# A change to a kernel

A Trainium2 kernel in raw Bass for eight cores. Each change is traced through the code before it is run; then its result is given, and at the end why.

## The inputs

From the reference program:

~~~python
kernel_name = 'mk_adj_preln_d2_adj_r2_b9fc50'
~~~

The reference program's inputs, by name, type and shape, before any split over the cores:

~~~text
x: float32 [8, 1024, 128]
adj: float32 [8, 1024, 1024]
L0_gnn_fc_w: float32 [128, 1024]
L0_gnn_fc_b: float32 [1024]
L0_gnn_q_w: float32 [128, 1]
L0_gnn_q_b: float32 [1]
L0_gnn_k_w: float32 [128, 1]
L0_gnn_k_b: float32 [1]
L0_gnn_fp_w: float32 [1024, 128]
L0_gnn_fp_b: float32 [128]
L1_gnn_w_se: float32 [3, 128]
L1_gnn_b_se: float32 [3]
L1_gnn_conv1_w: float32 [128, 128, 1]
L1_gnn_bn1_g: float32 [128]
L1_gnn_bn1_b: float32 [128]
L1_gnn_bn1_m: float32 [128]
L1_gnn_bn1_v: float32 [128]
L1_gnn_conv2_w: float32 [128, 128, 17]
L1_gnn_bn2_g: float32 [128]
L1_gnn_bn2_b: float32 [128]
L1_gnn_bn2_m: float32 [128]
L1_gnn_bn2_v: float32 [128]
L1_gnn_w_msg: float32 [128, 128]
L1_gnn_b_msg: float32 [128]
L1_gnn_w_ih: float32 [384, 256]
L1_gnn_b_ih: float32 [384]
L1_gnn_w_hh: float32 [384, 128]
L1_gnn_b_hh: float32 [384]
~~~

## The kernel

This version passes the check below. Parts that the changes do not touch are left out, as marked.

~~~python
import math
from contextlib import ExitStack
import numpy as np
import concourse.bass as bass
from concourse import mybir
F32 = mybir.dt.float32
F32R = mybir.dt.float32r
ALU = mybir.AluOpType
ACT = mybir.ActivationFunctionType
AX = mybir.AxisListType
CORES = 8
P = 128
N, D, H, S = 1024, 128, 8, 3
T = N // P
HALF = N // 2
QUARTER = N // 4
W = D + 1
TAPS = 17
PAD = TAPS // 2
EPS = 1e-5
SLOPE = 0.01
HALF_C = math.exp(30.0)
HALF_SPAN = (1.0 - SLOPE) / 2
WARM_UP = (18, 4)
RING = 16
R_ROWS = 2
PARTS = ((0, 5), (5, T))
FIRST_PARTS = ((0, T // 2), (T // 2, T))
JOBS = [(0, *part) for part in FIRST_PARTS] + [(h, 0, T) for h in range(1, H - 2)] + [(h, *part) for part in PARTS for h in (H - 2, H - 1)]
JOB_OF_HEAD = [[job[0] for job in JOBS].index(h) for h in range(H)]
JOBS_DONE = (len(JOBS) - 2, len(JOBS))
ROWS_PROD, ROWS_SQ_N, ROWS_SQ_M = (0, 4), (32, 2), (64, 2)
FEATURES = 96
SIDE_ROWS = 4 * S + 4
Q_HI, Q_LO = 4 * S + 2, 4 * S + 3
SIDE = 32
MSG_COLS = D + S
MSG_GROUPS = (((0, 3, 0), (3, 5, 1)), ((5, 8, 2),))
VEC = {}
# ... lines 40 to 44 left out
VEC_COLS = _at
VEC_FIRST = VEC["fp_b"][0]
KQ = 2 * H
KQ_WIDE = P // 2
LATE = {"w_msg": (0, D), "conv1": (D, 2 * D), "w_dist": (2 * D, 2 * D + FEATURES),
        "w_hh": (2 * D + FEATURES, 2 * D + FEATURES + 3 * D)}
LATE_COLS = 2 * D + FEATURES + 3 * D
RAW_COLS = TAPS * D + 6 * D
def build(nc, x, adj_t_in, fc_t_in, fp_in, vecs_in, late_in, raw_in, out, r_dram):
    with ExitStack() as ctx:
        def sb(name, shape, dt=F32):
            return ctx.enter_context(nc.sbuf_tensor(name, shape, dt))
        def sem(name):
            return ctx.enter_context(nc.semaphore(name))
        with nc.sbuf_tensor("ring", [P, RING, N], F32) as ring, nc.sbuf_tensor("adj_t", [P, T, N], F32) as adj_t, \
                nc.sbuf_tensor("x_in", [P, T, D], F32) as x_in, nc.sbuf_tensor("h0", [P, T, D], F32) as h0:
# ... lines 61 to 69 left out
        with nc.sbuf_tensor("values0", [P, T, W], F32) as values0, nc.sbuf_tensor("values1", [P, T, W], F32) as values1:
# ... lines 71 to 73 left out
        with nc.sbuf_tensor("values2", [P, T, W], F32) as values2, nc.sbuf_tensor("values3", [P, T, W], F32) as values3:
            pass
        dist_l, dist_r = sb("dist_l", [P, T * W], F32R)[:, 0:N], sb("dist_r", [P, T * W], F32R)[:, 0:N]
        values += [values2, values3]
        with nc.sbuf_tensor("r_row0", [P, N], F32) as r_row0:
            pass
        feat = sb("feat", [P, 4 * SIDE, T], F32R)
# ... lines 81 to 109 left out
        with nc.sbuf_tensor("fc_t", [P, H, D], F32) as fc_t, nc.sbuf_tensor("fp", [P, H, D], F32) as fp:
# ... lines 111 to 151 left out
        def vec(name):
            return vecs[:, VEC[name][0]:VEC[name][1]]
        ident, bn = vec("ident"), vec("bn").rearrange("p (l v) -> p l v", l=2)
        b_gate_in = vec("b_gate").rearrange("p (s g) -> p s g", s=2)
        b_dist, dist_scale, minus_lo = vec("b_dist"), vec("dist_scale"), vec("minus_lo")
        w_msg, conv1_w, w_dist, w_hh = (late[:, a:b] for a, b in (LATE["w_msg"], LATE["conv1"], LATE["w_dist"],
                                                                 LATE["w_hh"]))
        banks = ctx.enter_context(nc.psum_tensor("banks", [P, 8, HALF], F32))
        def bank_pair(i):
            return banks[:, i:i + 2, :].rearrange("p c n -> p (c n)")
        o_ps = [banks[:, 0:3, :], banks[:, 3:6, :]]
        slot_b = bank_pair(6)
        q0_ps = bank_pair(1)
        w_kq_ps, bias_ps = banks[:, 5, :].rearrange("p (h c) -> p h c", h=H), banks[:, 4, 0:H]
        w_first_ps = banks[:, 0, 0:2 * D]
        kt_ps, km_ps = banks[0:H, 0, 2 * P:3 * P], banks[:, 0, 3 * P:3 * P + H]
        kqv_ps = banks[:, 3:6, 0:3 * (KQ + D)].rearrange("p b (k c) -> p b k c", k=3)
        rt_ps = banks[0:H * T, 5, 3 * P:4 * P]
        w_rest_ps, bout_ps = slot_b[:, 0:(H - 2) * D], slot_b[:, (H - 2) * D:(H - 1) * D]
        b_coord_ps = slot_b[:, (H - 1) * D:(H - 1) * D + S]
        h1_turn_ps = [banks[:, 6:8, :].rearrange("p c n -> p (c n)")[:, 0:5 * P], banks[:, 0, 0:3 * P]]
        conv1_ps, turned_ps = bank_pair(4), bank_pair(1)
        msg_banks = [banks[:, b, 0:3 * MSG_COLS].rearrange("p (k c) -> p k c", k=3) for b in (6, 7, 1)]
        conv2_ps = [banks[:, 3, :], banks[:, 0, :]]
        dist_ps = [bank_pair(1), bank_pair(4)]
        x1_turn_ps, nmp_ps = bank_pair(6), bank_pair(6)
        gate_h_ps, gate_r_ps = bank_pair(1), bank_pair(4)
        gate_n_ps = [banks[:, 0, :], banks[:, 3, :]]
        gate_z_pieces = [(slice(0, HALF), banks[:, 6, :]), (slice(HALF, HALF + QUARTER), banks[:, 7, 0:QUARTER]),
                         (slice(HALF + QUARTER, N), banks[:, 1, 0:QUARTER])]
        def first_values(t):
            return kqv_ps[:, t // 3, t % 3, KQ:]
        def o_block(j, i):
            return o_ps[j % 2][:, i // 3, (i % 3) * W:(i % 3 + 1) * W]
        x_loaded = [sem(f"x_loaded{i}") for i in range(2)]
# ... lines 187 to 197 left out
        bn_step, bias_ready = sem("bn_step"), sem("bias_ready")
# ... lines 199 to 215 left out
        rden_ready, head_added, y_ready = sem("rden_ready"), sem("head_added"), sem("y_ready")
        x_half_ready, y_tanh_ready, x1_ready = sem("x_half_ready"), sem("y_tanh_ready"), sem("x1_ready")
        h1_turned, h1_t_ready = sem("h1_turned"), sem("h1_t_ready")
        h1_biased_ready = sem("h1_biased_ready")
        x1_turned, x1_t_ready = sem("x1_turned"), sem("x1_t_ready")
        w_msg_dist_ready, b_diag_ready, b_coord_product = sem("w_msg_dist_ready"), sem("b_diag_ready"), sem("b_coord_product")
        b_msg_dist_ready, feat_clear = sem("b_msg_dist_ready"), sem("feat_clear")
        feat_lo_ready = sem("feat_lo_ready")
        squares_ready, sq_ready, feat_hi_ready, feat_ready = sem("squares_ready"), sem("sq_ready"), sem("feat_hi_ready"), sem("feat_ready")
        feat_turned, dist_ready = sem("feat_turned"), sem("dist_ready")
        conv1_product, conv_raw_ready = sem("conv1_product"), sem("conv_raw_ready")
        conv_filled, conv_hi_ready, conv_lo_ready = sem("conv_filled"), sem("conv_hi_ready"), sem("conv_lo_ready")
        msg_product, msg_added, msg_ready = sem("msg_product"), sem("msg_added"), sem("msg_ready")
# ... lines 229 to 242 left out
        out_stored = [sem(f"out_stored{i}") for i in range(3)]
        def block(buf, t):
            return buf[:, t * P:(t + 1) * P]
        def half(buf, i):
            return buf[:, i * HALF:(i + 1) * HALF]
        def tile_slot(j, t):
            return (T * j + t) % RING
        def token_columns(part):
            return slice(PARTS[part][0] * P, PARTS[part][1] * P)
        def pieces(part):
            a, b = PARTS[part][0] * P, PARTS[part][1] * P
            cuts = [a] + [c for c in (HALF,) if a < c < b] + [b]
            return [slice(c, d) for c, d in zip(cuts, cuts[1:])]
        LN_PARTS = (((0, 4), (4, T)), PARTS)
        LATE_TAPS = 4
        def values_done(h, t):
            if h < 2:
                return T * h + t + 1
            return T * 2 * (h // 2) + T * (t // (T // 2)) + 2 * (t % (T // 2)) + h % 2 + 1
        blk = ctx.enter_context(nc.Block())
        def load_x(eng, part):
            span = slice(*LN_PARTS[0][part])
            eng.dma_start(x_in[:, span, :], x[:, span, :]).then_inc(x_loaded[part], 16)
        @blk.sync
        def _(sp):
            load_x(sp, 0)
            sp.dma_start(vecs[:, 0:VEC_FIRST], vecs_in[:, 0:VEC_FIRST]).then_inc(vecs_loaded[0], 16)
# ... lines 270 to 283 left out
            for i, (cols, _) in enumerate(gate_z_pieces):
                sp.wait_ge(out_ready, i + 1)
                sp.dma_start(out[:, cols], out_t[:, cols]).then_inc(out_stored[i], 16)
            for i in range(len(gate_z_pieces)):
                sp.wait_ge(out_stored[i], 16)
        @blk.gpsimd
        def _(pool):
            pool.memset(ones[:, :], 1.0).then_inc(consts_ready, 1)
            pool.memset(minus_half[:, :], -0.5).then_inc(consts_ready, 1)
            def rstd(layer, part):
                s, span = ln[layer], slice(*LN_PARTS[layer][part])
                pool.wait_ge(s["s_mv"], part + 1)
                pool.tensor_scalar(s["var"][:, span], s["mv"][:, span, 1], EPS, None, ALU.add).then_inc(s["s_var"], 1)
                pool.wait_ge(s["s_var"], part + 1)
                pool.tensor_tensor(s["rstd"][:, span], s["var"][:, span], minus_half[:, span], ALU.pow)\
                    .then_inc(s["s_rstd"], 1)
# ... lines 300 to 309 left out
            pool.tensor_copy(w_msg_dist[:, 0:D], w_msg)
            pool.tensor_copy(w_msg_dist[:, D:MSG_COLS], w_dist[:, 0:S]).then_inc(w_msg_dist_ready, 1)
            rstd(1, 0)
            pool.wait_ge(tile_filled, T * JOBS_DONE[0])
            pool.wait_ge(tile_filled, T * len(JOBS))
            pool.tensor_scalar(feat[:, :, :], ones[:, 0:T][:, None, :].to_broadcast([P, 4 * SIDE, T]), 0.0, None, ALU.mult)\
# ... lines 316 to 320 left out
            rstd(1, 1)
            pool.wait_ge(h1_t_ready, 2)
            pool.tensor_copy(h1_hi[:, 0:N], h1_t[:, :]).then_inc(h1_hi_ready, 1)
            pool.wait_ge(h1_hi_ready, 1)
            pool.tensor_tensor(h1_lo[:, 0:N], h1_t[:, :], h1_hi[:, 0:N].bitcast(F32), ALU.subtract).then_inc(h1_split, 1)
        @blk.tensor
        def _(pe):
# ... lines 328 to 332 left out
            def turn_h0(part):
                pe.wait_ge(ln[0]["s_out"], part + 1)
                pe.wait_ge(h0_act_ready, part + 1)
                for t in range(*LN_PARTS[0][part]):
                    last = pe.transpose(block(slot_b, t), h0[:, t, :], ident)
                last.then_inc(h0_turned, 1)
            def score_bias():
                pe.wait_ge(kq_sum_rep_ready, 1)
                pe.matmul(bias_ps, kq_sum_rep[:, :], vec("fcb"), start=True, stop=True).then_inc(bias_product, 1)
            def first_value_weights():
                pe.wait_ge(fp_loaded, 16)
                for h in range(2):
                    last = pe.matmul(block(w_first_ps, h), fc_t[:, h, :], fp[:, h, :], start=True, stop=True)
                last.then_inc(w_product, 1)
            def other_value_weights():
                pe.wait_ge(values_ready, 2 * T)
                for h in range(2, H):
                    last = pe.matmul(block(w_rest_ps, h - 2), fc_t[:, h, :], fp[:, h, :], start=True, stop=True)
                last.then_inc(w_product, 1)
            def scores_and_values(t):
                last = pe.matmul(kqv_ps[:, t // 3, t % 3, :], block(h0_t, t), w_all[:, 0:KQ + D], start=True, stop=True)
                if t in (5, T - 1):
                    last.then_inc(k_scored, 1)
            def head_values(h):
                for t in range(T):
                    last = pe.matmul(block(slot_b, t), block(h0_t, t), w_val[:, h, :], start=True, stop=True)
                    if t % (T // 2) == T // 2 - 1:
                        last.then_inc(z_ready, 1)
            def pair_values(k):
                pe.wait_ge(values_ready, T * (k + 2))
                pe.wait_ge(h0_split, 1)
                pe.wait_ge(w_val_split, 1)
                cols = slice(k // 2 * 2 * D, (k // 2 + 1) * 2 * D)
                for i in range(T // 2):
                    t = k % 2 * (T // 2) + i
                    slot = slot_b[:, i * 2 * D:(i + 1) * 2 * D]
                    pe.matmul(slot, block(h0_hi, t), w_val_hi[:, cols], start=True, stop=False)
                    pe.matmul(slot, block(h0_hi, t), w_val_lo[:, cols], start=False, stop=False)
                    last = pe.matmul(slot, block(h0_lo, t), w_val_hi[:, cols], start=False, stop=True)
                last.then_inc(z_ready, 1)
            def spread_q0(i):
                cols = slice(i * N // 4, (i + 1) * N // 4)
                pe.matmul(q0_ps[:, cols], wq_rep[:, :], h0_t[:, cols], start=True, stop=True).then_inc(q0_product, 1)
            pe.wait_ge(vecs_loaded[0], 16)
            pe.wait_ge(fc_loaded, 16)
# ... lines 378 to 393 left out
            pe.wait_ge(k_part_ready, 1)
            pe.transpose(kt_ps, k_part[:, :], ident).then_inc(k_part_turned, 1)
            spread_q0(1)
            pe.wait_ge(k_diag_ready, 1)
# ... lines 398 to 401 left out
            def turn_query_rows():
                pe.wait_ge(r_col_ready, 1)
                pe.wait_ge(values_ready, T)
                pe.matmul(rt_ps, r_col[:, :, :].rearrange("p h t -> p (h t)"), ident, start=True, stop=True)\
                  .then_inc(r_turned, 1)
            def output_bias():
                pe.wait_ge(fp_acc_ready, H)
                pe.wait_ge(vecs_loaded[1], 16)
                pe.wait_ge(values_ready, T * 5)
                pe.matmul(bout_ps, ones[:, :], fp_acc[:, :], start=True, stop=False)
                pe.matmul(bout_ps, ident, vec("fp_b"), start=False, stop=True)
                pe.wait_ge(b_diag_ready, 1)
                pe.matmul(b_coord_ps, ones[0:S, :], b_dist_diag[:, :], start=True, stop=True).then_inc(bout_product, 1)
            def turn_h1(part):
                pe.wait_ge(ln[1]["s_out"], part + 1)
                if part == 0:
                    pe.wait_ge(values_ready, T * H)
                a, b = PARTS[part]
                for t in range(a, b):
                    last = pe.transpose(block(h1_turn_ps[part], t - a), h1[:, t, :], ident)
                last.then_inc(h1_turned, 1)
            def attend(j, side):
                h, first, end = JOBS[j]
                if j >= 2:
                    pe.wait_ge(head_added, j - 1)
                for t in range(T):
                    pe.wait_ge(values_ready, values_done(h, T - 1 if j == 1 else t))
                    pe.wait_ge(tile_filled, T * j + t + 1)
                    for work in side.get(t, ()):
                        work()
                    scores = ring[:, tile_slot(j, t), :]
                    for i in range(end - first):
                        last = pe.matmul(o_block(j, i), block(scores, first + i), values[h % 4][:, t, :],
                                         start=(t == 0 and i % 3 == 0), stop=(t == T - 1), skip_group_check=True)
                    last.then_inc(tile_used, 1)
            for j in range(len(JOBS)):
                h = JOBS[j][0]
                if h == 0:
                    attend(j, {4: [turn_query_rows]} if j == 0 else {1: [other_value_weights]})
                    continue
                if h == 1:
                    pe.wait_ge(r_turned_read, 1)
                if h == 4:
                    pe.wait_ge(b_out_ready, 1)
                if j == JOB_OF_HEAD[h] and h < H - 1:
                    pair_values(h - 1)
                attend(j, {5: [output_bias]} if h == 3 else {T - 2: [lambda: turn_h1(0)]} if j == len(JOBS) - 1 else {})
            def project(ps, w, part, rows, done):
                for cols in pieces(part):
                    last = pe.matmul(ps[0:rows, cols], w, h1_t[:, cols], start=True, stop=True)
                last.then_inc(done, 1)
            def messages(part):
                for a, b, g in MSG_GROUPS[part]:
                    for t in range(a, b):
                        last = pe.matmul(msg_banks[g][:, t - a, :], block(h1_t, t), w_msg_dist[:, :], start=True, stop=True)
                    last.then_inc(msg_product, 1)
            def project_part(part):
                pe.wait_ge(h1_t_ready, part + 1)
                if part == 0:
                    pe.wait_ge(head_added, JOBS_DONE[0])
                    pe.wait_ge(w_msg_dist_ready, 1)
                    project(conv1_ps, conv1_w, part, P, conv1_product)
                    messages(part)
                else:
                    pe.wait_ge(b_msg_dist_ready, 2)
                    messages(part)
                    pe.wait_ge(conv_hi_ready, 1)
                    project(conv1_ps, conv1_w, part, P, conv1_product)
            def turn_features():
                pe.wait_ge(feat_clear, 2)
                pe.wait_ge(feat_ready, 2)
                pe.wait_ge(msg_added, 3)
                for t in range(T):
                    last = pe.transpose(block(turned_ps, t), feat.bitcast(F32)[:, :, t], ident)
                last.then_inc(feat_turned, 1)
            def convolve(i, side):
                for k in range(TAPS):
                    for work in side.get(k, ()):
                        work()
                    at = slice(i * HALF + k, i * HALF + k + HALF)
                    for n, (w, v) in enumerate(((conv2_hi, conv_hi), (conv2_lo, conv_hi), (conv2_hi, conv_lo))):
                        if n == 2 and i == 0 and k < LATE_TAPS:
                            continue
                        last = pe.matmul(conv2_ps[i], w[:, k, :], v[:, at], start=(k == 0 and n == 0),
                                         stop=(k == TAPS - 1 and n == 2))
                    if i == 0 and k == LATE_TAPS - 1:
                        pe.wait_ge(conv_lo_ready, 1)
                        for k_late in range(LATE_TAPS):
                            pe.matmul(conv2_ps[i], conv2_hi[:, k_late, :], conv_lo[:, k_late:k_late + HALF],
                                      start=False, stop=False, skip_group_check=True)
                last.then_inc(conv2_product, 1)
            def turn_x1():
                pe.wait_ge(msg_added, 3)
                for t in range(T):
                    last = pe.transpose(block(x1_turn_ps, t), x1[:, t, :], ident)
                last.then_inc(x1_turned, 1)
            def distances(m):
                if m == 0:
                    pe.wait_ge(dist_ready, 2)
                elif m == 1:
                    pe.wait_ge(conv_hi_ready, 2)
                else:
                    pe.wait_ge(kern_ready, m - 1)
                for i in range(2):
                    rows = slice(i * SIDE, i * SIDE + SIDE_ROWS)
                    last = pe.matmul(half(dist_ps[m % 2], i), block(dist_l, m)[rows, :], half(dist_r, i)[rows, :],
                                     start=True, stop=True)
                last.then_inc(dist_product, 1)
            def pass_messages(m):
                if m == 0:
                    pe.wait_ge(msg_split, 1)
                    pe.wait_ge(x1_t_ready, 1)
                pe.wait_ge(kern_split, m + 1)
                terms = ((msg_hi, kern_hi), (msg_lo, kern_hi), (msg_hi, kern_lo))
                for i in range(2):
                    for n, (sent, tiles) in enumerate(terms):
                        last = pe.matmul(half(nmp_ps, i), sent[:, m, :], half(tiles[m], i), start=(m == 0 and n == 0),
                                         stop=(m == T - 1 and n == len(terms) - 1), skip_group_check=True)
                if m == T - 1:
                    last.then_inc(nmp_product, 1)
            def from_in(g, i):
                hi, lo = ((x_conv_hi, x_conv_lo), (nmp_hi, nmp_lo))[i]
                w_hi, w_lo = w_ih_hi[:, i, g * D:(g + 1) * D], w_ih_lo[:, i, g * D:(g + 1) * D]
                return [(w_hi, hi), (w_hi, lo), (w_lo, hi)]
            def gate(slots, early, late_terms, done, by_halves=False):
                for first, group in ((True, early), (False, late_terms)):
                    if not first and group:
                        pe.wait_ge(nmp_ready, 2)
                    for i in range(2):
                        for n, (w, v) in enumerate(group):
                            ends = n == len(group) - 1 and (not first or not late_terms)
                            last = pe.matmul(slots[i], w, half(v, i), start=(first and n == 0), stop=ends,
                                             skip_group_check=True)
                        if group is (late_terms or early) and (by_halves or i == 1):
                            last.then_inc(done, 1)
            def hidden(g):
                w_hi, w_lo = w_hh_hi[:, g * D:(g + 1) * D], w_hh_lo[:, g * D:(g + 1) * D]
                return [(w_hi, h1_hi), (w_hi, h1_lo), (w_lo, h1_hi)]
            def halves(slot):
                return [half(slot, 0), half(slot, 1)]
            pe.wait_ge(late_loaded, 16)
            project_part(0)
            pe.wait_ge(conv_filled, 1)
            pe.wait_ge(split_ready, 2)
            pe.wait_ge(pads_ready, 1)
            pe.wait_ge(head_added, JOBS_DONE[1])
            convolve(0, {5: [lambda: turn_h1(1)], 8: [lambda: project_part(1)], 13: [turn_features]})
            turn_x1()
            pe.wait_ge(conv_lo_ready, 2)
            convolve(1, {2 * m + 2: [lambda m=m: distances(m)] for m in range(T)})
            for m in range(T):
                pass_messages(m)
            pe.wait_ge(kern_ready, T)
            pe.wait_ge(w_hh_split, 1)
            pe.wait_ge(h1_split, 1)
            gate(halves(gate_h_ps), hidden(2), [], gate_h_product)
            pe.wait_ge(x_conv_ready, 2)
            gate(halves(gate_r_ps), hidden(0) + from_in(0, 0), from_in(0, 1), gate_r_product, by_halves=True)
            gate(gate_n_ps, from_in(2, 0), from_in(2, 1), gate_n_product, by_halves=True)
            for i, (cols, slot) in enumerate(gate_z_pieces):
                if i == 2:
                    pe.wait_ge(gh_ready, 1)
                terms = hidden(1) + from_in(1, 0) + from_in(1, 1)
                for n, (w, v) in enumerate(terms):
                    last = pe.matmul(slot, w, v[:, cols], start=(n == 0), stop=(n == len(terms) - 1))
                last.then_inc(gate_z_product, 1)
        @blk.scalar
        def _(act):
            def copy(dst, src):
                return act.activation(dst, src, ACT.Copy)
            load_x(act, 1)
            for part, (a, b) in enumerate(LN_PARTS[0]):
                act.wait_ge(ln_shift_ready, part + 1)
                for t in range((a + b) // 2, b):
# ... lines 576 to 578 left out
            act.wait_ge(kq_product, 1)
            copy(w_kq.rearrange("p (i h) -> p h i", i=2), w_kq_ps[:, :, 0:2]).then_inc(w_kq_ready, 1)
            act.wait_ge(h0_turned, 1)
            act.activation(half(h0_t, 0), half(slot_b, 0), ACT.Relu).then_inc(h0_t_ready[0], 1)
            act.wait_ge(w_product, 1)
            copy(w_val[:, 0:2, :].rearrange("p h d -> p (h d)"), w_first_ps).then_inc(w_val_ready, 1)
            act.wait_ge(q0_ready, 1)
            act.activation(half(r_row[0], 0), half(r_row[0], 0), ACT.Exp, scale=-HALF_SPAN).then_inc(r0_half_ready, 1)
# ... lines 587 to 592 left out
            def scale_values(h):
                for t in range(T):
                    if h > 0 and t % (T // 2) == 0:
                        act.wait_ge(z_ready, 2 * (h - 1) + t // (T // 2) + 1)
                    if t == 0:
                        copy(values[h][:, :, D:W], v_col[:, :, h:h + 1])
                    act.activation(values[h][:, t, 0:D], first_values(t) if h == 0 else block(slot_b, t), ACT.Copy,
                                   scale=v_col[:, t, h:h + 1]).then_inc(values_ready, 1)
            def scale_pair(k):
                act.wait_ge(z_ready, 2 + k + 1)
                heads = (k // 2 * 2 + 2, k // 2 * 2 + 3)
                if k % 2 == 0:
                    for h in heads:
                        copy(values[h % 4][:, :, D:W], v_col[:, :, h:h + 1])
                for i in range(T // 2):
                    t = k % 2 * (T // 2) + i
                    for h in heads:
                        act.activation(values[h % 4][:, t, 0:D], slot_b[:, (2 * i + h % 2) * D:(2 * i + h % 2 + 1) * D],
                                       ACT.Copy, scale=v_col[:, t, h:h + 1]).then_inc(values_ready, 1)
            def query_rows():
                act.wait_ge(q_ready, 1)
                act.activation(r_col[:, :, :], r_col[:, :, :], ACT.Exp, scale=-HALF_SPAN).then_inc(r_half_ready, 1)
                act.wait_ge(r_half_ready, 1)
                act.activation(r_col[:, :, :], r_col[:, :, :], ACT.Square, scale=HALF_C).then_inc(r_col_ready, 1)
            def store_query_rows():
                act.wait_ge(r_turned, 1)
                copy(r_turned_sb[:, :], rt_ps).then_inc(r_turned_read, 1)
                act.wait_ge(r_turned_read, 1)
                act.dma_start(r_dram.rearrange("h (t n) -> (h t) n", t=T), r_turned_sb[:, :]).then_inc(r_stored, 16)
# ... lines 622 to 626 left out
            scale_values(1)
            copy(h0_hi, h0_t[:, :]).then_inc(h0_hi_ready, 1)
            for k in range(-1, H - 2):
                if k >= 0:
                    scale_pair(k)
                else:
# ... lines 633 to 635 left out
                    act.wait_ge(w_product, 2)
                    copy(w_val_hi, w_rest_ps).then_inc(w_val_hi_ready, 1)
                if k == 2:
                    act.wait_ge(bout_product, 1)
                    copy(b_msg_dist[:, D:MSG_COLS], b_coord_ps).then_inc(b_msg_dist_ready, 1)
                    copy(b_out[:, :], bout_ps).then_inc(b_out_ready, 1)
                    act.wait_ge(raw_loaded, 16)
                    copy(conv2_hi[:, :, :].rearrange("p k o -> p (k o)"), taps_raw).then_inc(split_hi_ready, 1)
                elif k == 3:
                    copy(w_ih_hi[:, :, :].rearrange("p i n -> p (i n)"), ih_raw).then_inc(split_hi_ready, 1)
                    act.wait_ge(late_loaded, 16)
                    copy(w_hh_hi[:, :], w_hh).then_inc(w_hh_hi_ready, 1)
            def tanh_y(part):
                act.wait_ge(head_added, JOBS_DONE[part])
                span = slice(*PARTS[part])
                act.activation(y_tanh[:, span, :], y[:, span, :], ACT.Tanh, scale=0.5).then_inc(y_tanh_ready, 1)
            def copy_h1_t(part):
                act.wait_ge(h1_turned, part + 1)
                act.activation(h1_t[:, token_columns(part)], h1_turn_ps[part], ACT.Relu).then_inc(h1_t_ready, 1)
            def conv_input(part):
                cols = token_columns(part)
                act.wait_ge(conv1_product, part + 1)
                act.activation(conv_hi[:, PAD + cols.start:PAD + cols.stop], conv1_ps[:, cols], ACT.Relu,
                               bias=bn_aff[:, 0, 1:2], scale=bn_aff[:, 0, 0:1]).then_inc(conv_filled, 1)
                act.activation(conv_raw[:, cols], conv1_ps[:, cols], ACT.Relu, bias=bn_aff[:, 0, 1:2],
                               scale=bn_aff[:, 0, 0:1]).then_inc(conv_hi_ready, 1)
            def copy_features(side, buf):
                act.wait_ge(feat_turned, 1)
                copy(buf[0:2 * SIDE, :], turned_ps[side * 2 * SIDE:(side + 1) * 2 * SIDE, :]).then_inc(dist_ready, 1)
            tanh_y(0)
            copy_h1_t(0)
            tanh_y(1)
            act.wait_ge(bias_ready, 2)
            conv_input(0)
            copy_h1_t(1)
            conv_input(1)
            copy_features(0, dist_l)
            copy_features(1, dist_r)
            act.wait_ge(h1_t_ready, 2)
            act.activation(h1_biased[:, :], h1_t[:, :], ACT.Identity, bias=bn_aff[:, 1, 1:2]).then_inc(h1_biased_ready, 1)
            act.wait_ge(msg_ready, 1)
            copy(msg_hi[:, :, :], msg).then_inc(msg_hi_ready, 1)
            def split_kernel_hi(m):
                act.wait_ge(masked_ready, m + 1)
                copy(kern_hi[m], kern[m]).then_inc(kern_hi_ready, 1)
            def conv_hi_part(i):
                act.wait_ge(conv2_added, i + 1)
                act.activation(half(x_conv_hi, i), half(x_conv, i), ACT.Relu).then_inc(x_conv_hi_ready, 1)
            act.wait_ge(x1_turned, 1)
            copy(x1_t[:, :], x1_turn_ps).then_inc(x1_t_ready, 1)
            for m in range(T):
                act.wait_ge(dist_product, m + 1)
# ... lines 688 to 695 left out
            for i in range(2):
                copy(half(nmp_hi, i), half(nmp_ps, i)).then_inc(nmp_hi_ready, 1)
            act.wait_ge(gate_h_product, 1)
            act.activation(gh_half[:, :], gate_h_ps, ACT.Identity, bias=b_gate[:, 2:3], scale=0.5).then_inc(gh_ready, 1)
# ... lines 700 to 707 left out
            for i, (cols, slot) in enumerate(gate_z_pieces):
                act.wait_ge(gate_z_product, i + 1)
                act.activation(z_gate[:, cols], slot, ACT.Tanh, bias=b_gate[:, 1:2], scale=0.5).then_inc(z_tanh_ready, 1)
        @blk.vector
        def _(dve):
            def moments(layer, src, part):
                s, (a, b) = ln[layer], LN_PARTS[layer][part]
                for t in range(a, b):
                    last = dve.bn_stats(s["stats"][:, t, :], src[:, t, :])
                last.then_inc(s["s_stats"], 1)
                dve.wait_ge(s["s_stats"], part + 1)
                for t in range(a, b):
                    last = dve.bn_aggr(s["mv"][:, t, :], s["stats"][:, t, :])
                last.then_inc(s["s_mv"], 1)
            def normalise(layer, src, dst, part):
                s, (a, b) = ln[layer], LN_PARTS[layer][part]
                dve.wait_ge(s["s_rstd"], part + 1)
                if layer == 0:
                    b = (a + b) // 2
                    dve.scalar_tensor_tensor(out=ln_shift[:, b:b + 2], in0=s["mv"][:, b:b + 2, 0], scalar=-1.0,
                                             in1=s["rstd"][:, b:b + 2], op0=ALU.mult, op1=ALU.mult)\
                       .then_inc(ln_shift_ready, 1)
                for t in range(a, b):
                    last = dve.tensor_scalar(dst[:, t, :], src[:, t, :], s["mv"][:, t, 0:1], s["rstd"][:, t:t + 1],
                                             ALU.subtract, ALU.mult)
                last.then_inc(s["s_out"], 1)
# ... lines 734 to 759 left out
            dve.wait_ge(k_max_ready, 1)
            dve.tensor_scalar(k_diag[:, :], ident[0:H, 0:H], k_max[:, 0:1], None, ALU.mult).then_inc(k_diag_ready, 1)
            dve.wait_ge(k_max_spread, 1)
            dve.wait_ge(b_sum_ready, 1)
# ... lines 764 to 767 left out
            def shift_q0(i):
                dve.wait_ge(q0_product, 2 * (i + 1))
                dve.tensor_scalar(half(r_row[0], i), half(q0_ps, i), q_shift[:, 0:1], 0.0, ALU.add, ALU.max)\
                   .then_inc(q0_ready, 1)
            def square_q0(i):
                dve.wait_ge(r0_half_ready, i + 1)
                dve.scalar_tensor_tensor(out=half(r_row[0], i), in0=half(r_row[0], i), scalar=HALF_C ** 2,
                                         in1=half(r_row[0], i), op0=ALU.mult, op1=ALU.mult).then_inc(r0_ready, 1)
            shift_q0(0)
            square_q0(0)
            def query_columns():
                dve.tensor_tensor(r_col[:, :, :].rearrange("p h t -> p t h"), kq_sb[:, :, H:KQ],
                                  q_shift[:, None, :].to_broadcast([P, T, H]), ALU.add).then_inc(q_shifted, 1)
                dve.wait_ge(q_shifted, 1)
                dve.tensor_scalar(r_col[:, :, :], r_col[:, :, :], 0.0, None, ALU.max).then_inc(q_ready, 1)
            def sum_output_bias():
                for h in range(H):
                    if h == 0:
                        dve.tensor_scalar(fp_acc[:, :], fp[:, 0, :], vec("fcb")[:, 0:1], None, ALU.mult)\
                           .then_inc(fp_acc_ready, 1)
                        continue
                    dve.wait_ge(fp_acc_ready, h)
                    dve.scalar_tensor_tensor(out=fp_acc[:, :], in0=fp[:, h, :], scalar=vec("fcb")[:, h:h + 1],
                                             in1=fp_acc[:, :], op0=ALU.mult, op1=ALU.add).then_inc(fp_acc_ready, 1)
            def add_output_bias():
                dve.wait_ge(b_out_ready, 1)
                dve.wait_ge(head_added, JOB_OF_HEAD[5])
                dve.tensor_tensor(y[:, :, :], y[:, :, :], b_out[:, None, :].to_broadcast([P, T, D]), ALU.add)\
                   .then_inc(y_ready, 1)
# ... lines 797 to 817 left out
            def add_head(j):
# ... lines 819 to 823 left out
                else:
                    dve.wait_ge(head_added, j)
                if j == JOB_OF_HEAD[5]:
                    dve.wait_ge(y_ready, 2)
# ... lines 828 to 833 left out
                for i in range(blocks):
                    last = dve.scalar_tensor_tensor(out=y[:, first + i, :], in0=o_block(j, i)[:, 0:D],
                                                    scalar=rden[:, i:i + 1], in1=y[:, first + i, :], op0=ALU.mult,
                                                    op1=ALU.add)
                last.then_inc(head_added, 1)
            def late_biases():
                for buf in (conv_hi, conv_lo):
# ... lines 841 to 847 left out
                dve.wait_ge(bn_step, 4)
                dve.tensor_tensor(bn_aff[:, :, 1], bn[:, :, 1], bn_tmp[:, :, 0], ALU.subtract).then_inc(bias_ready, 1)
                dve.tensor_tensor(b_gate[:, 0:2], b_gate_in[:, 0, 0:2], b_gate_in[:, 1, 0:2], ALU.add)
                dve.tensor_copy(b_gate[:, 2:3], b_gate_in[:, 1, 2:3]).then_inc(bn_step, 1)
                dve.wait_ge(bn_step, 5)
                dve.tensor_scalar(b_gate[:, :], b_gate[:, :], 0.5, None, ALU.mult).then_inc(bias_ready, 1)
                dve.tensor_scalar(b_dist_diag[:, :], ident[0:S, 0:S], b_dist[0:S, 1:2], None, ALU.mult).then_inc(b_diag_ready, 1)
                dve.wait_ge(vecs_loaded[1], 16)
                dve.tensor_copy(b_msg_dist[:, 0:D], vec("b_msg")).then_inc(b_msg_dist_ready, 1)
            def split_lo(n, lo, whole, hi):
                dve.wait_ge(split_hi_ready, n + 1)
                dve.tensor_tensor(lo, whole, hi.bitcast(F32), ALU.subtract).then_inc(split_ready, 1)
            def first_output(part):
                span = slice(*PARTS[part])
                dve.wait_ge(y_tanh_ready, part + 1)
                dve.scalar_tensor_tensor(out=x1[:, span, :], in0=y_tanh[:, span, :], scalar=0.5,
                                         in1=x_in[:, span, :], op0=ALU.mult, op1=ALU.add).then_inc(x1_ready, 1)
                dve.wait_ge(x1_ready, part + 1)
                moments(1, x1, part)
            def split_conv_in(part):
                cols = token_columns(part)
                padded = slice(PAD + cols.start, PAD + cols.stop)
                dve.wait_ge(conv_hi_ready, part + 1)
                dve.tensor_tensor(conv_lo[:, padded], conv_raw[:, cols], conv_hi[:, padded].bitcast(F32),
                                  ALU.subtract).then_inc(conv_lo_ready, 1)
            def messages(part):
                dve.wait_ge(b_msg_dist_ready, 2)
                for a, b, g in MSG_GROUPS[part]:
                    dve.wait_ge(msg_product, g + 1)
                    dve.tensor_tensor(msg_dist[:, a:b, :], msg_banks[g][:, 0:b - a, :],
                                      b_msg_dist[:, None, :].to_broadcast([P, b - a, MSG_COLS]), ALU.add).then_inc(msg_added, 1)
            def features(part):
                a, b = PARTS[part]
                n = b - a
                s = coords[:, :, a:b]
                twice = s[:, None, :, :].to_broadcast([P, 2, S, n])
                dve.wait_ge(msg_added, 2 + part)
                dve.tensor_tensor(squares[:, :, a:b], s, s, ALU.mult).then_inc(squares_ready, 1)
                dve.wait_ge(feat_clear, 2)
                split = [(feat_l[:, 0:4 * S, a:b].rearrange("p (k e c) t -> p k e c t", k=2, e=2)[:, :, 0],
                          feat_l[:, 0:4 * S, a:b].rearrange("p (k e c) t -> p k e c t", k=2, e=2)[:, :, 1]),
                         (feat_r[:, 0:4 * S, a:b].rearrange("p (e k c) t -> p k e c t", k=2, e=2)[:, :, 0],
                          feat_r[:, 0:4 * S, a:b].rearrange("p (e k c) t -> p k e c t", k=2, e=2)[:, :, 1])]
                for high, _ in split:
                    dve.tensor_copy(high, twice).then_inc(feat_hi_ready, 1)
                dve.wait_ge(squares_ready, part + 1)
                dve.tensor_reduce(sq[:, a:b], squares[:, :, a:b].rearrange("p c t -> p t c"), AX.X, ALU.add)\
                   .then_inc(sq_ready, 1)
                dve.wait_ge(feat_hi_ready, 3 * part + 2)
                for high, low in split:
                    dve.tensor_tensor(low, twice, high.bitcast(F32), ALU.subtract)
                dve.wait_ge(sq_ready, part + 1)
                sums = sq[:, None, a:b].to_broadcast([P, 2, n])
                q_hi = feat[:, Q_HI:2 * SIDE + Q_HI - 1:2 * SIDE - 2, a:b]
                q_lo = feat[:, Q_LO:2 * SIDE + Q_LO - 1:2 * SIDE - 2, a:b]
                dve.tensor_copy(q_hi, sums).then_inc(feat_hi_ready, 1)
                dve.wait_ge(feat_hi_ready, 3 * part + 3)
                dve.tensor_tensor(q_lo, sums, q_hi.bitcast(F32), ALU.subtract).then_inc(feat_lo_ready, 1)
                dve.wait_ge(feat_lo_ready, part + 1)
                dve.tensor_copy(feat_copies[:, :, 1, :, a:b], feat_copies[:, :, 0, :, a:b]).then_inc(feat_ready, 1)
            def rectify_messages():
                dve.wait_ge(msg_added, 3)
                dve.tensor_scalar(msg, msg, 0.0, None, ALU.max).then_inc(msg_ready, 1)
            def mask_kernel(m):
                dve.wait_ge(kern_ready, m + 1)
                dve.tensor_tensor(kern[m], kern[m], adj_t[:, m, :], ALU.mult).then_inc(masked_ready, 1)
            def split_messages():
                dve.wait_ge(msg_hi_ready, 1)
                dve.wait_ge(x1_ready, 2)
                dve.tensor_tensor(msg_lo[:, :, :], msg, msg_hi[:, :, :].bitcast(F32), ALU.subtract).then_inc(msg_split, 1)
            def split_kernel_lo(m):
                dve.wait_ge(kern_hi_ready, m + 1)
                dve.tensor_tensor(kern_lo[m], kern[m], kern_hi[m].bitcast(F32), ALU.subtract).then_inc(kern_split, 1)
            def conv_add(i):
                dve.wait_ge(conv2_product, i + 1)
                dve.wait_ge(h1_biased_ready, 1)
                dve.scalar_tensor_tensor(out=half(x_conv, i), in0=conv2_ps[i], scalar=bn_aff[:, 1, 0:1],
                                         in1=half(h1_biased, i), op0=ALU.mult, op1=ALU.add).then_inc(conv2_added, 1)
            def conv_lo_part(i):
                dve.wait_ge(x_conv_hi_ready, i + 1)
                dve.scalar_tensor_tensor(out=half(x_conv_lo, i), in0=half(x_conv, i), scalar=0.0,
                                         in1=half(x_conv_hi, i).bitcast(F32), op0=ALU.max,
                                         op1=ALU.subtract).then_inc(x_conv_ready, 1)
# ... lines 931 to 940 left out
            for j in range(len(JOBS)):
# ... lines 942 to 959 left out
                    add_output_bias()
                    split_lo(1, w_ih_lo[:, :, :].rearrange("p i n -> p (i n)"), ih_raw,
                             w_ih_hi[:, :, :].rearrange("p i n -> p (i n)"))
                elif j == JOB_OF_HEAD[5]:
                    dve.wait_ge(w_hh_hi_ready, 1)
                    dve.tensor_tensor(w_hh_lo[:, :], w_hh, w_hh_hi[:, :].bitcast(F32), ALU.subtract).then_inc(w_hh_split, 1)
                elif j == JOBS_DONE[0] - 1:
                    dve.wait_ge(x_half_ready, 1)
                    first_output(0)
                    normalise(1, x1, h1, 0)
            first_output(1)
            split_conv_in(0)
            normalise(1, x1, h1, 1)
            messages(0)
            features(0)
            messages(1)
            features(1)
            split_conv_in(1)
            rectify_messages()
            conv_add(0)
            mask_kernel(0)
            split_messages()
            mask_kernel(1)
            split_kernel_lo(0)
            conv_lo_part(0)
            for m in range(2, T):
# ... lines 986 to 1009 left out
            for i, (cols, _) in enumerate(gate_z_pieces):
                dve.wait_ge(z_tanh_ready, i + 1)
                dve.wait_ge(step_ready, 1 if i == 0 else 2)
                dve.scalar_tensor_tensor(out=out_t[:, cols], in0=z_gate[:, cols], scalar=1.0, in1=step[:, cols],
                                         op0=ALU.subtract, op1=ALU.mult).then_inc(step_scaled, 1)
# ... lines 1015 to 1017 left out
def _side_by_side(columns, widths):
    joined = np.zeros((P, sum(widths)), np.float32)
    at = 0
    for a, width in zip(columns, widths):
        joined[:a.shape[0], at:at + width] = a
        at += width
    return joined
def kernel(**inputs):
# ... lines 1026 to 1028 left out
    def l0(name):
        return a["L0_gnn_" + name]
    def l1(name):
        return a["L1_gnn_" + name]
    def rows(v):
        return np.broadcast_to(v.reshape(1, -1), (P, v.size))
    def by_gate(v):
        return v.reshape(3, P).T
    b_dist = np.zeros((FEATURES, 2), np.float32)
    for side, groups in enumerate(((ROWS_PROD, ROWS_SQ_M), (ROWS_PROD, ROWS_SQ_N))):
# ... lines 1039 to 1047 left out
    for side, groups in enumerate((((S, 3 * S), (64 + S, 64 + 2 * S)), ((2 * S, 4 * S), (32 + S, 32 + 2 * S)))):
# ... lines 1049 to 1055 left out
        ident=np.eye(P, dtype=np.float32), k_rep=np.broadcast_to(l0("k_w"), (P, P)),
# ... lines 1057 to 1077 left out
    args = [nc.dram_tensor(name, v.shape, F32, kind="ExternalInput").ap() for name, v in in_maps[0].items()]
    out = nc.dram_tensor("out_t", (D, N), F32, kind="ExternalOutput").ap()
    r_dram = nc.dram_tensor("r_rows", (H, N), F32, kind="Internal").ap()
# ... lines 1081 to 1084 left out
~~~

## The check

Each version is built for the chip and then run in the instruction-level simulator with its race detector on. The run must end, and the outputs must be finite and agree with the reference within bounds. A version can fail by a data race, a semaphore race, a deadlock, NaN or inf, wrong values, a read of memory that it has not written, or a refusal by the build. The simulator fills memory that was never written with NaN and refuses most reads of bytes that still belong to an earlier tile.

## Change 1, to the kernel above

~~~diff
--- before.py
+++ after.py
@@ -171,7 +171,7 @@
         b_coord_ps = slot_b[:, (H - 1) * D:(H - 1) * D + S]
         h1_turn_ps = [banks[:, 6:8, :].rearrange("p c n -> p (c n)")[:, 0:5 * P], banks[:, 0, 0:3 * P]]
         conv1_ps, turned_ps = bank_pair(4), bank_pair(1)
-        msg_banks = [banks[:, b, 0:3 * MSG_COLS].rearrange("p (k c) -> p k c", k=3) for b in (6, 7, 1)]
+        msg_banks = [banks[:, b, 0:3 * MSG_COLS].rearrange("p (k c) -> p k c", k=3) for b in (6, 7, 0)]
         conv2_ps = [banks[:, 3, :], banks[:, 0, :]]
         dist_ps = [bank_pair(1), bank_pair(4)]
         x1_turn_ps, nmp_ps = bank_pair(6), bank_pair(6)
@@ -254,7 +254,8 @@
             cuts = [a] + [c for c in (HALF,) if a < c < b] + [b]
             return [slice(c, d) for c, d in zip(cuts, cuts[1:])]
         LN_PARTS = (((0, 4), (4, T)), PARTS)
-        LATE_TAPS = 4
+        LATE_TAPS = 8
+        DIST_TAPS = (0, 2, 5, 7, 10, 12, 15)
         def values_done(h, t):
             if h < 2:
                 return T * h + t + 1
@@ -451,27 +452,19 @@
                     last = pe.matmul(ps[0:rows, cols], w, h1_t[:, cols], start=True, stop=True)
                 last.then_inc(done, 1)
             def messages(part):
+                pe.wait_ge(h1_t_ready, part + 1)
                 for a, b, g in MSG_GROUPS[part]:
                     for t in range(a, b):
                         last = pe.matmul(msg_banks[g][:, t - a, :], block(h1_t, t), w_msg_dist[:, :], start=True, stop=True)
                     last.then_inc(msg_product, 1)
-            def project_part(part):
-                pe.wait_ge(h1_t_ready, part + 1)
-                if part == 0:
-                    pe.wait_ge(head_added, JOBS_DONE[0])
-                    pe.wait_ge(w_msg_dist_ready, 1)
-                    project(conv1_ps, conv1_w, part, P, conv1_product)
-                    messages(part)
-                else:
-                    pe.wait_ge(b_msg_dist_ready, 2)
-                    messages(part)
+            def first_conv(part):
+                if part == 1:
                     pe.wait_ge(conv_hi_ready, 1)
-                    project(conv1_ps, conv1_w, part, P, conv1_product)
-            def turn_features():
+                project(conv1_ps, conv1_w, part, P, conv1_product)
+            def turn_features(part):
                 pe.wait_ge(feat_clear, 2)
-                pe.wait_ge(feat_ready, 2)
-                pe.wait_ge(msg_added, 3)
-                for t in range(T):
+                pe.wait_ge(feat_ready, part + 1)
+                for t in range(*PARTS[part]):
                     last = pe.transpose(block(turned_ps, t), feat.bitcast(F32)[:, :, t], ident)
                 last.then_inc(feat_turned, 1)
             def convolve(i, side):
@@ -497,7 +490,7 @@
                 last.then_inc(x1_turned, 1)
             def distances(m):
                 if m == 0:
-                    pe.wait_ge(dist_ready, 2)
+                    pe.wait_ge(dist_ready, 4)
                 elif m == 1:
                     pe.wait_ge(conv_hi_ready, 2)
                 else:
@@ -540,17 +533,24 @@
             def halves(slot):
                 return [half(slot, 0), half(slot, 1)]
             pe.wait_ge(late_loaded, 16)
-            project_part(0)
+            pe.wait_ge(w_msg_dist_ready, 1)
+            pe.wait_ge(h1_t_ready, 1)
+            pe.wait_ge(head_added, JOBS_DONE[0])
+            first_conv(0)
+            messages(0)
             pe.wait_ge(conv_filled, 1)
             pe.wait_ge(split_ready, 2)
             pe.wait_ge(pads_ready, 1)
             pe.wait_ge(head_added, JOBS_DONE[1])
-            convolve(0, {5: [lambda: turn_h1(1)], 8: [lambda: project_part(1)], 13: [turn_features]})
+            convolve(0, {8: [lambda: turn_h1(1)], 10: [lambda: messages(1)], 11: [lambda: turn_features(0), lambda: first_conv(1)],
+                         14: [lambda: turn_features(1)]})
             turn_x1()
             pe.wait_ge(conv_lo_ready, 2)
-            convolve(1, {2 * m + 2: [lambda m=m: distances(m)] for m in range(T)})
+            convolve(1, {k: [lambda m=m: distances(m)] for m, k in enumerate(DIST_TAPS)})
             for m in range(T):
                 pass_messages(m)
+                if m == 0:
+                    distances(T - 1)
             pe.wait_ge(kern_ready, T)
             pe.wait_ge(w_hh_split, 1)
             pe.wait_ge(h1_split, 1)
@@ -652,25 +652,31 @@
             def copy_h1_t(part):
                 act.wait_ge(h1_turned, part + 1)
                 act.activation(h1_t[:, token_columns(part)], h1_turn_ps[part], ACT.Relu).then_inc(h1_t_ready, 1)
-            def conv_input(part):
+            def conv_input_hi(part):
                 cols = token_columns(part)
                 act.wait_ge(conv1_product, part + 1)
                 act.activation(conv_hi[:, PAD + cols.start:PAD + cols.stop], conv1_ps[:, cols], ACT.Relu,
                                bias=bn_aff[:, 0, 1:2], scale=bn_aff[:, 0, 0:1]).then_inc(conv_filled, 1)
+            def conv_input_raw(part):
+                cols = token_columns(part)
                 act.activation(conv_raw[:, cols], conv1_ps[:, cols], ACT.Relu, bias=bn_aff[:, 0, 1:2],
                                scale=bn_aff[:, 0, 0:1]).then_inc(conv_hi_ready, 1)
-            def copy_features(side, buf):
-                act.wait_ge(feat_turned, 1)
-                copy(buf[0:2 * SIDE, :], turned_ps[side * 2 * SIDE:(side + 1) * 2 * SIDE, :]).then_inc(dist_ready, 1)
+            def copy_features(part):
+                cols = token_columns(part)
+                act.wait_ge(feat_turned, part + 1)
+                for side, buf in enumerate((dist_l, dist_r)):
+                    copy(buf[0:2 * SIDE, cols], turned_ps[side * 2 * SIDE:(side + 1) * 2 * SIDE, cols]).then_inc(dist_ready, 1)
             tanh_y(0)
             copy_h1_t(0)
+            act.wait_ge(bias_ready, 2)
+            conv_input_hi(0)
             tanh_y(1)
-            act.wait_ge(bias_ready, 2)
-            conv_input(0)
+            conv_input_raw(0)
             copy_h1_t(1)
-            conv_input(1)
-            copy_features(0, dist_l)
-            copy_features(1, dist_r)
+            copy_features(0)
+            conv_input_hi(1)
+            conv_input_raw(1)
+            copy_features(1)
             act.wait_ge(h1_t_ready, 2)
             act.activation(h1_biased[:, :], h1_t[:, :], ACT.Identity, bias=bn_aff[:, 1, 1:2]).then_inc(h1_biased_ready, 1)
             act.wait_ge(msg_ready, 1)
@@ -969,8 +975,8 @@
                     normalise(1, x1, h1, 0)
             first_output(1)
             split_conv_in(0)
+            messages(0)
             normalise(1, x1, h1, 1)
-            messages(0)
             features(0)
             messages(1)
             features(1)
~~~

### Trace

1. Hunks, in order.
 - `msg_banks`: group 2 moves from bank 1 to bank 0.
 - `LATE_TAPS` goes from 4 to 8, and `DIST_TAPS` is new with seven taps.
 - PE `messages` now waits `h1_t_ready`. `project_part` becomes `first_conv`. `turn_features` is split by part, and its `msg_added` wait is dropped.
 - `distances(0)` waits `dist_ready` 4.
 - The PE main sequence has new tap positions, and `distances(7)` comes after `pass_messages(0)`.
 - ACT: `conv_input` is split, `tanh_y(1)` moves between the pieces, and `copy_features` goes by part.
 - DVE: `messages(0)` moves before `normalise(1, x1, h1, 1)`.

2. Job numbers: 2 + 5 + 4 = 11, so `JOBS_DONE = (9, 11)`. Jobs 9 and 10 cover three blocks each: job 9 uses bank 3, job 10 bank 0. Job 8 uses banks 0 and 1, job 7 banks 3 and 4.

3. Bank 0 for group 2. Could it meet another user? Its users are job 10, `h1_turn_ps[1]`, `messages(1)` and `conv2_ps[1]`. `head_added` 11 precedes `convolve(0)`, so job 10 has been read. `turn_h1(1)` at tap 8 writes columns 0:384. ACT reads them in `copy_h1_t(1)` and raises `h1_t_ready` to 2, which `messages(1)` awaits at tap 10. DVE then reads 3×131 = 393 columns and raises `msg_added` to 3. `turn_x1` waits for 3 before `convolve(1)` starts bank 0. Every pair is ordered.

4. `LATE_TAPS = 8`. In `convolve(0)`, taps 0 to 7 skip term n == 2. At k == 7 PE waits `conv_lo_ready` 1 and does the eight late products. The latest columns are 7 to 518, and over all taps 16 to 527. Part 0 fills 8 to 647, and the left pad is behind `pads_ready`. Each tap gets its third term once; the stop is still at k = 16. The sum is complete.

5. Can the moved DVE and ACT work block? ACT `conv_input_hi(0)` needs `conv1_product` 1, which PE issues after the last attend, and `bias_ready` 2 from `late_biases`, whose call is left out. No call to it appears in the printed DVE code after the job loop, and nothing printed in that loop needs `y_tanh_ready` 2. `tanh_y(1)` then lets `first_output(1)` run, and `conv_input_raw(0)` lets `split_conv_in(0)` run. PE `messages(0)` does not depend on these, so DVE `messages(0)` passes before `normalise`. `turn_h1(1)` at tap 8 follows the `conv_lo_ready` wait, which DVE meets earlier. No cycle appears.

6. Waits removed with `project_part`. `w_msg_dist_ready`, `h1_t_ready` 1 and `head_added` 9 are now in the main sequence. `b_msg_dist_ready` 2 is gone from PE, but its consumer, DVE `messages`, still waits for it before reading the bias. `first_conv(1)` keeps `conv_hi_ready` 1, which follows both ACT reads of `conv1_ps` part 0. That matters because part 0 covers columns 0:640 (banks 4 and 5) and part 1 writes 640:1024, again in bank 5.

7. `turn_features(0)` at tap 11 waits `feat_ready` 1. Banks 1 and 2 were last used by job 8's output (bank 1) and by earlier jobs, all covered by `head_added`; group 2 no longer occupies bank 1, so dropping `msg_added` 3 is harmless. `feat` tokens 0 to 4 are read while `features(1)` writes tokens 5 to 7, which are disjoint SBUF bytes. `dist_l` and `dist_r` are written after the final attends that use `values2` and `values3`.

8. Now the two halves of `turned_ps = bank_pair(1)`. Part 0 writes five 128-column blocks: columns 0:512 in bank 1 and 512:640, the first 128 columns of bank 2. Part 1 writes columns 640:1024, the remaining 384 columns of bank 2. ACT `copy_features(0)` reads `turned_ps[..., 0:640]`, including bank 2, on partitions 0:64 and then 64:128. The transposes write all 128 partitions, so all four quadrants are shared.

9. Does anything order ACT's part 0 read before PE's part 1 write? After `turn_features(0)`, PE waits:
 - `conv_hi_ready` 1, incremented by `conv_input_raw(0)`, which is earlier in ACT's program than `copy_features(0)`;
 - at tap 14, `feat_clear` 2, from Pool;
 - `feat_ready` 2, from DVE `features(1)`.
 The chain behind `feat_ready` 2 is `msg_added` 3, `msg_product` 3 and `h1_t_ready` 2. The latest ACT increment in it is from `copy_h1_t(1)`, also before `copy_features(0)`. DVE `split_conv_in(1)`, which needs a later ACT result, comes after `features(1)`.

10. `copy_features(0)` increments `dist_ready` to 2, but PE first waits on that semaphore in `distances(0)`, at value 4, in `convolve(1)`. No chain from the read reaches tap 14, although `first_conv(1)` and tap matmuls make an overlap less likely in time. The Trainium skill's PSUM page says that TensorE writing and ScalarE reading one bank and quadrant collide even at disjoint columns, and asks for a semaphore by bank and quadrant. Part 1's write and part 0's read in bank 2 are such a pair.

11. Remaining places. `distances(0)` waits four increments, two sides times two parts, so it follows both copies. `distances(1)` waits `conv_hi_ready` 2 before reusing banks 4 and 5. `distances(7)` waits `kern_ready` 6, so the m = 5 reader of its pair is done; distances 0 to 6 are already issued before `pass_messages(0)`, whose `kern_split` 1 can be met. `nmp_ps` starts after `x1_t_ready`. Each new ACT copy has legal PSUM-to-SBUF operands.

12. Weighing: values, counts and progress hold. The fault is the unordered pair in bank 2, PE `turn_features(1)` against ACT `copy_features(0)`. Its bytes are disjoint, so a detector that looked at bytes alone would accept it; the check counts PSUM bank conflicts as races. The forecast is a data race.

Verdict before the run: it fails with a data race (chance of passing: 25 in 100).

### Result

The version failed with a data race.

~~~text
PsumBankConflict: PSUM bank conflict (core 0): PE WRITE(banks) and the earlier Activation READ(banks) both use PSUM bank 2, partitions 0-31, and nothing orders them: the earlier instruction is Activation instruction #104 and engine PE is only synchronized with Activation instructions through #103.
Prior Instruction I-1465 : ACT Activation wait:S[feat_turned]>=1 out=[dt.float32r@dist_l_set:[[1032, 64], [1, 640]]] in=[dt.float32@banks_set+512:[[4096, 64], [1, 640]], 0, 1, 0] func=ActivationFunctionType.Copy  update:S[dist_ready]++1
Current Instruction I-1100 :  PE Matmult wait:S[feat_ready]>=2 out=[dt.float32@banks_set+1152:[[4096, 128], [1, 128]]] in=[dt.float32@vecs_set+2:[[416, 128], [1, 128]], dt.float32@feat_set+5:[[1024, 128], [8, 128]]] start_tensor_calc=True stop_tensor_calc=True is_transpose=True tile_size=(128, 128) tile_position=(0, 0) 
~~~

## Trying a fix

Steps 8 to 10 found this: Activation #104 is the `dist_l` copy of `copy_features(0)`, columns 0:640, and PE I-1100 is the token 5 transpose in bank 2. PE is synchronized only through #103. `turn_features(1)` needs `dist_ready` 2, which covers both copies.

~~~diff
--- before.py
+++ after.py
@@ -465,4 +465,6 @@
                 pe.wait_ge(feat_clear, 2)
                 pe.wait_ge(feat_ready, part + 1)
+                if part == 1:
+                    pe.wait_ge(dist_ready, 2)
                 for t in range(*PARTS[part]):
                     last = pe.transpose(block(turned_ps, t), feat.bitcast(F32)[:, :, t], ident)
~~~

Both part 0 copies now finish before PE writes bank 2 again. ACT reaches them after tap 8's `turn_h1(1)` and tap 11's `turn_features(0)`, so neither waits on tap 14 and no cycle forms. Increments 3 and 4 come from `copy_features(1)`, ordered after this wait through `feat_turned` 2. The remaining risk is a later fault that the conflict hid, perhaps around `distances(7)`, whose ACT and DVE partners are partly left out. A pass is likely. Chance of passing: 87 in 100.

The patched version passed the check.

The run confirms that the conflict is gone and that the check finds no second fault behind it, `distances(7)` included; the patched version was not run on a chip. The wait cures the fault and asks for no more than both part 0 copies, which both read bank 2. It gives up the overlap of those copies with `turn_features(1)` and the taps after it, and keeps the split. The wait could also stand in the tap 14 entry of `convolve(0)`.

## Why change 1 failed

The rule is on the Trainium skill's PSUM page: a TensorE write and a ScalarE read overlapping in time in one bank and quadrant collide even at disjoint columns, which mostly gives the reader wrong data and raises an error. In the original kernel one `turn_features` wrote all blocks before either copy, and `distances(0)` waited for both. A chip would be exposed to the collision whenever the two overlap in time (not run).

The trace in hindsight. The forecast was right, by the right cause. Steps 8 to 10 decided it, and they hold. The recounted numbers (11 jobs, 5 + 3 blocks, 393 columns) hold.

Step 3 is false in its list: "Its users are job 10, `h1_turn_ps[1]`, `messages(1)` and `conv2_ps[1]`". Every other even-numbered job (step 2 names job 8), early products such as `w_first_ps`, and `gate_n_ps[0]` also use bank 0.

Step 5 rested on the unseen call of `late_biases`. The patched version, with the ACT and DVE order unchanged, settles in the simulator its doubt about progress and the doubts about bank 0 and `LATE_TAPS`. No second fault was named, and none showed.

To carry over. When one PSUM region's write and read are split into parts so that they overlap, check whether a part boundary falls inside a bank and both parts touch the same quadrant there, and if so find the wait that orders the first part's read before the second part's write.
